# A change to a kernel

A Trainium2 kernel in Tile. Each change is traced through the code before it is run; then its result is given, and at the end why.

## The inputs

From the reference program:

~~~python
kernel_name = 'mk_macaron_d2_jaxref_r8_cc1d8a'
~~~

The reference program's inputs, by name, type and shape:

~~~text
L0_attn_in_features: float32 [8, 512, 128]
L0_attn_W_q: float32 [128, 128]
L0_attn_W_k: float32 [128, 128]
L0_attn_W_v: float32 [128, 128]
L0_attn_W_o: float32 [128, 128]
L0_ffn_router_w: float32 [128, 8]
L0_ffn_router_b: float32 [8]
L0_ffn_W1: float32 [8, 128, 512]
L0_ffn_b1: float32 [8, 512]
L0_ffn_W2: float32 [8, 512, 128]
L0_ffn_b2: float32 [8, 128]
L1_attn_rms_mix_w: float32 [128]
L1_attn_rms_ffn_w: float32 [128]
L1_attn_Wg: float32 [128, 128]
L1_attn_bg: float32 [128]
L1_attn_Wv: float32 [128, 128]
L1_attn_bv: float32 [128]
L1_attn_Wd: float32 [128, 128]
L1_attn_bd: float32 [128]
L1_attn_W_gate: float32 [384, 128]
L1_attn_W_up: float32 [384, 128]
L1_attn_W_out: float32 [128, 384]
L1_ffn_weight: float32 [128, 128]
L1_ffn_bias: float32 [128]
~~~

## The kernel

This version passes the check below.

~~~python
from contextlib import ExitStack
import concourse.bass as bass
import concourse.tile as tile
from concourse import mybir
from concourse.bass import ts
from concourse._compat import with_exitstack
F32 = mybir.dt.float32
BF16 = mybir.dt.bfloat16
I32 = mybir.dt.int32
AF = mybir.ActivationFunctionType
ALU = mybir.AluOpType
AX = mybir.AxisListType
PSUM = bass.MemoryType.PSUM
P = 128
S = 512
NT = S // P
NE = 8
NFC = 4
NH, DK = 16, 8
NR = 4
FB = 32
NGF = 3
C_ID, C_WT, C_MASK, C_ONE, C_ALL = 0, 128, 160, 164, 168
V_MIX, V_FFN, V_BG, V_BV, V_BD, V_BQ = range(6)
@with_exitstack
def kernel_body(
    ctx: ExitStack,
    tc: tile.TileContext,
    x: bass.AP,
    w1: bass.AP,
    b1: bass.AP,
    w2: bass.AP,
    b2: bass.AP,
    rw: bass.AP,
    rb: bass.AP,
    wattn: bass.AP,
    wmix: bass.AP,
    wout: bass.AP,
    vecs: bass.AP,
    wq8: bass.AP,
    consts: bass.AP,
    rope: bass.AP,
    consts_bf: bass.AP,
    sel: bass.AP,
    out: bass.AP,
    stages: int = 6,
):
    nc = tc.nc
    nb = x.shape[1] // S
    scale = 1.0 / float(DK) ** 0.5
    cpool = ctx.enter_context(tc.tile_pool(name="const", bufs=1))
    xpool = ctx.enter_context(tc.tile_pool(name="xs", bufs=1))
    wk = ctx.enter_context(tc.tile_pool(name="wk", bufs=2))
    small = ctx.enter_context(tc.tile_pool(name="small", bufs=4))
    p_big = ctx.enter_context(tc.tile_pool(name="p_big", bufs=2, space=PSUM))
    p_acc = ctx.enter_context(tc.tile_pool(name="p_acc", bufs=2, space=PSUM))
    p_sm = ctx.enter_context(tc.tile_pool(name="p_sm", bufs=2, space=PSUM))
    X = []
    for b in range(nb):
        xt = xpool.tile([P, S], F32, tag=f"x{b}", name=f"x{b}")
        X.append(xt)
    def const(name, ap, dtype=F32):
        t = cpool.tile(list(ap.shape), dtype, tag=name, name=name)
        nc.sync.dma_start(out=t, in_=ap)
        return t
    nc.sync.dma_start(out=X[0], in_=x[:, ts(0, S)])
    cst = const("cst", consts)
    rw_s = const("rw_s", rw)
    rb_s = cpool.tile([P, NE], F32, tag="rb_s", name="rb_s")
    nc.sync.dma_start(out=rb_s, in_=rb.partition_broadcast(P))
    sel_s = const("sel_s", sel)
    b1_s = const("b1_s", b1)
    b2_s = const("b2_s", b2)
    w1_s, w2_s = [], []
    for e in range(NE):
        a = cpool.tile([P, NFC * P], F32, tag=f"w1_{e}", name=f"w1_{e}")
        nc.sync.dma_start(out=a, in_=w1[e])
        w1_s.append(a)
        a = cpool.tile([P, NFC, P], F32, tag=f"w2_{e}", name=f"w2_{e}")
        nc.scalar.dma_start(out=a, in_=w2[e].rearrange("(c p) d -> p c d", p=P))
        w2_s.append(a)
    for b in range(1, nb):
        nc.sync.dma_start(out=X[b], in_=x[:, ts(b, S)])
    rope_s = const("rope_s", rope)
    cbf = const("cbf", consts_bf, BF16)
    wattn_s = const("wattn_s", wattn)
    vec_s = const("vec_s", vecs)
    wq8_s = const("wq8_s", wq8)
    wmix_s = const("wmix_s", wmix)
    wout_s = const("wout_s", wout)
    cos, sin = rope_s[:, 0:S], rope_s[:, S : 2 * S]
    ident = cst[:, C_ID : C_ID + P]
    expert_rank = cst[:, C_WT : C_WT + NT * NE].rearrange("p (t e) -> p t e", e=NE)
    ident_bf, neg_nm, neg_mn = cbf[:, 0:P], cbf[:, P : 2 * P], cbf[:, 2 * P : 3 * P]
    wq_t, wqs_t, wk_t, wks_t, wv_t, wo_t = (wattn_s[:, ts(i, P)] for i in range(6))
    mean_w = cpool.tile([P, P], F32, tag="mean_w", name="mean_w")
    nc.gpsimd.memset(mean_w, 1.0 / P)
    mhalf = cpool.tile([P, NT], F32, tag="mhalf", name="mhalf")
    nc.gpsimd.memset(mhalf, -0.5)
    half_bq = cpool.tile([P, 1], F32, tag="half_bq", name="half_bq")
    nc.vector.tensor_scalar_mul(half_bq, vec_s[:, V_BQ : V_BQ + 1], 0.5)
    nstat = []
    for k in range(2):
        t = cpool.tile([P, NT, NR, P], F32, tag=f"nstat{k}", name=f"nstat{k}")
        nc.gpsimd.memset(t, 0.0)
        nstat.append(t)
    vpad = []
    for k in range(2):
        t = cpool.tile([P, NT * NH, 32], F32, tag=f"vpad{k}", name=f"vpad{k}")
        nc.gpsimd.memset(t, 0.0)
        nc.gpsimd.memset(t[:, :, DK : DK + 1], 1.0)
        vpad.append(t)
    def psum_row(name):
        return p_sm.tile([P, S], F32, tag="sm", name=name)
    def transposed(dst, src):
        nc.tensor.transpose(dst, src, ident)
    def rstd_rows(sq, eps, name):
        ms = psum_row(f"ms_{name}")
        for t in range(NT):
            nc.tensor.matmul(
                ms[:, t : t + 1], sq[:, ts(t, P)], mean_w[:, 0:1], start=True, stop=True
            )
        ve = small.tile([P, NT], F32, tag="ve", name=f"ve_{name}")
        nc.vector.tensor_scalar_add(ve, ms[:, 0:NT], eps)
        rs = small.tile([P, NT], F32, tag="rs", name=f"rs_{name}")
        nc.gpsimd.tensor_tensor(rs, ve, mhalf, ALU.pow)
        rows = psum_row(f"rr_{name}")
        for t in range(NT):
            nc.tensor.matmul(
                rows[:, ts(t, P)], rs[:, t : t + 1].to_broadcast([P, P]), ident,
                start=True, stop=True,
            )
        return rows
    def layernorm(b, name):
        mean = psum_row(f"mean_{name}")
        nc.tensor.matmul(mean, mean_w, X[b], start=True, stop=True)
        xc = wk.tile([P, S], F32, tag="xc", name=f"xc_{name}")
        nc.vector.tensor_tensor(xc, X[b], mean, ALU.subtract)
        sq = wk.tile([P, S], F32, tag="sq", name=f"sq_{name}")
        nc.scalar.activation(sq, xc, AF.Square)
        rows = rstd_rows(sq, 1e-5, name)
        u = wk.tile([P, S], F32, tag="u", name=f"u_{name}")
        nc.vector.tensor_tensor(u, xc, rows, ALU.mult)
        return u
    def bcast(t, n):
        return t.unsqueeze(2).to_broadcast([P, NT, n])
    def first_of_max(l, name):
        m = small.tile([P, NT], F32, tag="rt_m", name=f"m_{name}")
        nc.vector.tensor_reduce(m, l, AX.X, ALU.max)
        k = small.tile([P, NT, NE], F32, tag="rt_k", name=f"k_{name}")
        nc.vector.tensor_tensor(k, l, bcast(m, NE), ALU.is_equal)
        nc.vector.tensor_tensor(k, k, expert_rank, ALU.mult)
        km = small.tile([P, NT], F32, tag="rt_km", name=f"km_{name}")
        nc.vector.tensor_reduce(km, k, AX.X, ALU.max)
        oh = small.tile([P, NT, NE], F32, tag="rt_oh", name=f"oh_{name}")
        nc.vector.tensor_tensor(oh, expert_rank, bcast(km, NE), ALU.is_equal)
        return m, oh
    def moe_pre(b, s):
        name = f"{s}_{b}"
        u = layernorm(b, name)
        lp = psum_row(f"lp_{name}")
        for t in range(NT):
            nc.tensor.matmul(
                lp[:, ts(t, NE)], u[:, ts(t, P)], rw_s, start=True, stop=True
            )
        lg = small.tile([P, NT, NE], F32, tag="rt_l", name=f"lg_{name}")
        nc.vector.tensor_tensor(
            lg, lp[:, 0 : NT * NE].rearrange("p (t e) -> p t e", e=NE),
            rb_s.unsqueeze(1).to_broadcast([P, NT, NE]), ALU.add,
        )
        m1, oh1 = first_of_max(lg, f"a{name}")
        l2 = small.tile([P, NT, NE], F32, tag="rt_l", name=f"l2_{name}")
        nc.vector.scalar_tensor_tensor(l2, oh1, -3.0e38, lg, ALU.mult, ALU.add)
        m2, oh2 = first_of_max(l2, f"b{name}")
        ex = small.tile([P, NT], F32, tag="rt_e", name=f"ex_{name}")
        nc.vector.tensor_tensor(ex, m2, m1, ALU.subtract)
        nc.scalar.activation(ex, ex, AF.Exp)
        g1 = small.tile([P, NT], F32, tag="rt_g1", name=f"g1_{name}")
        nc.vector.tensor_scalar_add(g1, ex, 1.0)
        nc.vector.reciprocal(g1, g1)
        g2 = small.tile([P, NT], F32, tag="rt_g2", name=f"g2_{name}")
        nc.vector.tensor_tensor(g2, ex, g1, ALU.mult)
        nc.vector.tensor_tensor(oh1, oh1, bcast(g1, NE), ALU.mult)
        nc.vector.tensor_tensor(oh2, oh2, bcast(g2, NE), ALU.mult)
        c = small.tile([P, NT, NE], F32, tag="rt_c", name=f"c_{name}")
        nc.vector.tensor_tensor(c, oh1, oh2, ALU.add)
        cp = psum_row(f"cp_{name}")
        for t in range(NT):
            nc.tensor.matmul(
                cp[0:NE, ts(t, P)], c[:, t, :], ident, start=True, stop=True
            )
        ct = wk.tile([NE, S], F32, tag="ct", name=f"ct_{name}")
        nc.scalar.copy(ct, cp[0:NE, :])
        return u, ct
    def moe_main(b, s, state, hook):
        name = f"{s}_{b}"
        u, ct = state
        acc = p_acc.tile([P, S], F32, tag="acc", name=f"acc_{name}")
        nc.tensor.matmul(acc, b2_s, ct, start=True, stop=False)
        pend = None
        def second(e, hs):
            for fc in range(NFC):
                nc.tensor.matmul(
                    acc, w2_s[e][:, fc, :], hs[:, fc, :],
                    start=False, stop=(e == NE - 1 and fc == NFC - 1),
                )
        for e in range(NE):
            cb = psum_row(f"cb_{name}_{e}")
            nc.tensor.matmul(cb, sel_s[:, ts(e, P)], ct, start=True, stop=True)
            hs = wk.tile([P, NFC, S], F32, tag="hs", name=f"hs_{name}_{e}")
            for f2 in range(NFC // 2):
                hp = p_big.tile([P, 2, S], F32, tag="big", name=f"hp_{name}_{e}_{f2}")
                for k in range(2):
                    fc = 2 * f2 + k
                    nc.tensor.matmul(
                        hp[:, k, :], w1_s[e][:, ts(fc, P)], u, start=True, stop=True
                    )
                    hr = wk.tile([P, S], F32, tag="hr", name=f"hr_{name}_{e}_{fc}", bufs=3)
                    i = e * NFC + fc
                    nc.scalar.activation(hr, hp[:, k, :], AF.Relu, bias=b1_s[:, i : i + 1])
                    nc.vector.tensor_tensor(hs[:, fc, :], hr, cb, ALU.mult)
            if pend is not None:
                second(*pend)
            pend = (e, hs)
            if e == 2:
                hook()
        second(*pend)
        nc.vector.scalar_tensor_tensor(X[b], acc, 0.5, X[b], ALU.mult, ALU.add)
    def attn_pre(b, s):
        u = layernorm(b, f"{s}_{b}")
        def roped(w_a, w_b, n):
            pa = p_big.tile([P, 2, S], F32, tag="big", name=f"pp_{n}_{b}")
            nc.tensor.matmul(pa[:, 0, :], w_a, u, start=True, stop=True)
            nc.tensor.matmul(pa[:, 1, :], w_b, u, start=True, stop=True)
            ta = wk.tile([P, S], F32, tag="b0", name=f"ta_{n}_{b}")
            nc.vector.tensor_tensor(ta, pa[:, 0, :], cos, ALU.mult)
            tb = wk.tile([P, S], F32, tag="b1", name=f"tb_{n}_{b}")
            nc.vector.tensor_tensor(tb, pa[:, 1, :], sin, ALU.mult)
            nc.gpsimd.tensor_tensor(ta, ta, tb, ALU.add)
            return ta
        q, k = roped(wq_t, wqs_t, "q"), roped(wk_t, wks_t, "k")
        qm, km = [], []
        for r in range(NR):
            sr = (r + 1) % NR
            t = wk.tile([P, S], F32, tag=f"a{r}", name=f"qm{r}_{b}")
            nc.scalar.activation(t, q, AF.Copy, scale=cst[:, C_MASK + r : C_MASK + r + 1])
            qm.append(t)
            t = wk.tile([P, S], F32, tag=f"a{NR + r}", name=f"km{r}_{b}")
            nc.vector.tensor_scalar(
                t, k, cst[:, C_MASK + r : C_MASK + r + 1], cst[:, C_ONE + sr : C_ONE + sr + 1],
                ALU.mult, ALU.add,
            )
            km.append(t)
        vp = psum_row(f"vp_{b}")
        for t in range(NT):
            nc.tensor.matmul(vp[:, ts(t, P)], u[:, ts(t, P)], wv_t, start=True, stop=True)
        v = vpad[b % 2]
        nc.scalar.copy(v[:, :, 0:DK], vp.rearrange("p (a d) -> p a d", d=DK))
        return qm, km, v
    def attn_main(b, s, state, hook):
        qm, km, v = state
        ns = nstat[b % 2]
        hd = wk.tile([P, NT, P], F32, tag="hd", name=f"hd_{b}")
        hd5 = hd.rearrange("p t (j r d) -> p t j r d", j=4, r=NR)
        def maxima(r):
            c0 = DK * ((r + 1) % NR)
            for i in range(NT):
                n = (i + 1) * P
                for jp in range(2):
                    sc = p_big.tile([P, 2, S], F32, tag="big", name=f"sa_{b}_{r}_{i}_{jp}")
                    for k in range(2):
                        q = slice(32 * (2 * jp + k), 32 * (2 * jp + k) + 32)
                        nc.tensor.matmul(
                            sc[:, k, 0:n], qm[r][q, ts(i, P)], km[r][q, 0:n],
                            start=True, stop=False,
                        )
                    for k in range(2):
                        nc.tensor.matmul(
                            sc[:, k, n - P : n], ident_bf, neg_nm, start=False, stop=True
                        )
                    at = 64 * jp + c0
                    nc.vector.tensor_reduce(
                        ns[:, i, r, at : at + 33 : 32], sc[:, :, 0:n], AX.X, ALU.max,
                        negate=True,
                    )
            st = psum_row(f"st_{b}_{r}")
            for i in range(NT):
                transposed(st[:, ts(i, P)], ns[:, i, r, :])
            qa = wk.tile([P, S], F32, tag="c0", name=f"qa_{b}_{r}")
            nc.vector.tensor_tensor(qa, qm[r], st, ALU.add)
            return qa
        def weigh(r, qa):
            av = p_acc.tile([P, S], F32, tag="acc", name=f"av_{b}_{r}")
            pend = []
            def values(m, jp, pm):
                n = S - m * P
                for k in range(2):
                    j = 2 * jp + k
                    nc.tensor.matmul(
                        av[32 * j : 32 * j + 32, m * P :],
                        v[:, m * NH + NR * j + r, :],
                        pm[:, k, 0:n],
                        start=(m == 0), stop=(m == NT - 1),
                    )
            for jp in range(2):
                for m in range(NT):
                    n = S - m * P
                    sc = p_big.tile([P, 2, S], F32, tag="big", name=f"sb_{b}_{r}_{jp}_{m}")
                    for k in range(2):
                        q = slice(32 * (2 * jp + k), 32 * (2 * jp + k) + 32)
                        nc.tensor.matmul(
                            sc[:, k, 0:n], km[r][q, ts(m, P)], qa[q, m * P :],
                            start=True, stop=False,
                        )
                    for k in range(2):
                        nc.tensor.matmul(
                            sc[:, k, 0:P], ident_bf, neg_mn, start=False, stop=True
                        )
                    pm = wk.tile([P, 2, S], F32, tag="pm", name=f"pm_{b}_{r}_{jp}_{m}", bufs=4)
                    nc.scalar.activation(pm[:, :, 0:n], sc[:, :, 0:n], AF.Exp, scale=scale)
                    pend.append((m, jp, pm))
                    if len(pend) > 1:
                        values(*pend.pop(0))
            values(*pend.pop(0))
            avs = wk.tile([P, S], F32, tag="b0", name=f"avs_{b}_{r}")
            nc.scalar.copy(avs, av)
            avt = psum_row(f"avt_{b}_{r}")
            for t in range(NT):
                transposed(avt[:, ts(t, P)], avs[:, ts(t, P)])
            av4 = avt.rearrange("p (t j d) -> p t j d", t=NT, j=4)
            rd = small.tile([P, NT, 4, 1], F32, tag="rd", name=f"rd_{b}_{r}")
            nc.vector.reciprocal(rd, av4[:, :, :, DK : DK + 1])
            nc.vector.tensor_tensor(
                hd5[:, :, :, r, :], av4[:, :, :, 0:DK],
                rd.to_broadcast([P, NT, 4, DK]), ALU.mult,
            )
        pend = None
        for r in range(NR):
            qa = maxima(r)
            if pend is not None:
                weigh(*pend)
            pend = (r, qa)
            if r == 1:
                hook()
        weigh(*pend)
        hp = psum_row(f"hp_{b}")
        for t in range(NT):
            transposed(hp[:, ts(t, P)], hd[:, t, :])
        ht = wk.tile([P, S], F32, tag="b1", name=f"ht_{b}")
        nc.scalar.copy(ht, hp)
        y = psum_row(f"y_{b}")
        nc.tensor.matmul(y, wo_t, ht, start=True, stop=True)
        nc.vector.tensor_tensor(X[b], X[b], y, ALU.add)
    def quantized(src, g, name):
        am = small.tile([P, 16], F32, tag="q_am", name=f"am_{name}")[:, 0:g]
        nc.vector.tensor_reduce(am, src, AX.X, ALU.max, apply_absolute_value=True)
        sc = small.tile([P, 16], F32, tag="q_sc", name=f"sc_{name}")[:, 0:g]
        nc.vector.tensor_scalar(sc, am, 1.0 / 7.5, 1e-30, ALU.mult, ALU.max)
        rs = small.tile([P, 16], F32, tag="q_rs", name=f"rs_{name}")[:, 0:g]
        nc.vector.reciprocal(rs, sc)
        nsc = small.tile([P, 16], F32, tag="q_ns", name=f"nsc_{name}")[:, 0:g]
        nc.vector.tensor_scalar_mul(nsc, sc, -1.0)
        def work(k, dtype=F32):
            t = wk.tile([P, 16, FB], dtype, tag=f"a{k}", name=f"q{k}_{name}")
            return t[:, 0:g, :]
        def along(t):
            return t.unsqueeze(2).to_broadcast([P, g, FB])
        y = work(0)
        nc.gpsimd.tensor_tensor(y, src, along(rs), ALU.mult)
        iz, iv = work(1, I32), work(2, I32)
        nc.vector.tensor_scalar(
            iz, y.bitcast(I32), 0x7F800000, 0x7F800000, ALU.bitwise_xor, ALU.bitwise_and
        )
        nc.vector.tensor_scalar(iz, iz, 0x40000000, 0x01000000, ALU.min, ALU.add)
        nc.vector.tensor_scalar(iv, iz, -1.0, 0x7F000000, ALU.mult, ALU.add)
        z = work(3)
        nc.vector.tensor_tensor(z, y, iz.bitcast(F32), ALU.mult)
        r, d = work(4), work(5)
        big = 1.5 * 2.0**23
        nc.vector.tensor_scalar(r, z, big, big, ALU.add, ALU.subtract)
        nc.gpsimd.tensor_tensor(d, r, z, ALU.subtract)
        nc.vector.scalar_tensor_tensor(r, d, 0.5, r, ALU.is_ge, ALU.subtract)
        nc.vector.tensor_tensor(z, r, iv.bitcast(F32), ALU.mult)
        nc.gpsimd.tensor_tensor(y, z, along(nsc), ALU.mult)
        return y
    wd = quantized(wq8_s.rearrange("p (g k) -> p g k", k=FB), P // FB, "w")
    wdp = psum_row("wdp")
    transposed(wdp[:, 0:P], wd.rearrange("p g k -> p (g k)"))
    wd_t = cpool.tile([P, P], F32, tag="wd_t", name="wd_t")
    nc.scalar.copy(wd_t, wdp[:, 0:P])
    def fp6_pre(b, s):
        return layernorm(b, f"{s}_{b}")
    def fp6_main(b, s, u, hook):
        name = f"{s}_{b}"
        ut = wk.tile([P, S], F32, tag="b0", name=f"ut_{name}")
        nc.vector.transpose(ut, u)
        hook()
        xd = quantized(ut.rearrange("p (g k) -> p g k", k=FB), S // FB, name)
        xt = wk.tile([P, S], F32, tag="b1", name=f"xdt_{name}")
        nc.vector.transpose(xt, xd.rearrange("p g k -> p (g k)"))
        yp = psum_row(f"yp_{name}")
        nc.tensor.matmul(yp, wd_t, xt, start=True, stop=True)
        yh = wk.tile([P, S], F32, tag="c0", name=f"yh_{name}")
        nc.scalar.activation(yh, yp, AF.Identity, scale=0.5, bias=half_bq)
        nc.gpsimd.tensor_tensor(X[b], X[b], yh, ALU.add)
    def vec(i):
        return vec_s[:, i : i + 1]
    def rmsnorm(u, w, name):
        sq = wk.tile([P, S], F32, tag="sq", name=f"rsq_{name}")
        nc.scalar.activation(sq, u, AF.Square)
        rows = rstd_rows(sq, 1e-6, f"r{name}")
        xn = wk.tile([P, S], F32, tag="b0", name=f"xn_{name}")
        nc.vector.scalar_tensor_tensor(xn, u, w, rows, ALU.mult, ALU.mult)
        return xn
    def mix_pre(b, s):
        u = layernorm(b, f"{s}_{b}")
        return u, rmsnorm(u, vec(V_MIX), f"a{b}")
    def mix_main(b, s, state, hook):
        u, xn = state
        def gate(i, func, bias, n):
            pg = psum_row(f"pg{n}_{b}")
            nc.tensor.matmul(pg, wmix_s[:, ts(i, P)], xn, start=True, stop=True)
            t = wk.tile([P, S], F32, tag=f"a{i}", name=f"gt{n}_{b}")
            nc.scalar.activation(t, pg, func, bias=vec(bias))
            return t
        d = gate(2, AF.Sigmoid, V_BD, "d")
        g = gate(0, AF.Sigmoid, V_BG, "g")
        vv = gate(1, AF.Tanh, V_BV, "v")
        nc.vector.tensor_scalar(d, d, 0.998, 0.001, ALU.mult, ALU.add)
        nc.gpsimd.tensor_tensor(g, g, vv, ALU.mult)
        h = wk.tile([P, S], F32, tag="a3", name=f"scan_{b}")
        nc.vector.tensor_tensor_scan(h, d, g, 0.0, ALU.mult, ALU.add)
        nc.gpsimd.tensor_tensor(u, u, h, ALU.add)
        nc.gpsimd.tensor_tensor(X[b], X[b], u, ALU.add)
        hook()
        xf = rmsnorm(u, vec(V_FFN), f"b{b}")
        yo = p_acc.tile([P, S], F32, tag="acc", name=f"yo_{b}")
        for f in range(NGF):
            pg = p_big.tile([P, 2, S], F32, tag="big", name=f"gu_{b}_{f}")
            nc.tensor.matmul(pg[:, 0, :], wmix_s[:, ts(3 + f, P)], xf, start=True, stop=True)
            nc.tensor.matmul(pg[:, 1, :], wmix_s[:, ts(6 + f, P)], xf, start=True, stop=True)
            sg = wk.tile([P, S], F32, tag="a4", name=f"silu_{b}_{f}")
            nc.scalar.activation(sg, pg[:, 0, :], AF.Silu)
            nc.vector.tensor_tensor(sg, sg, pg[:, 1, :], ALU.mult)
            nc.tensor.matmul(
                yo, wout_s[:, f, :], sg, start=(f == 0), stop=(f == NGF - 1)
            )
        nc.vector.tensor_tensor(X[b], X[b], yo, ALU.add)
    layers = [
        (moe_pre, moe_main), (attn_pre, attn_main), (moe_pre, moe_main),
        (fp6_pre, fp6_main), (mix_pre, mix_main), (fp6_pre, fp6_main),
    ][:stages]
    work = [(s, b) for s in range(len(layers)) for b in range(nb)]
    states = {0: layers[0][0](0, 0)}
    for n, (s, b) in enumerate(work):
        def hook(n=n + 1):
            if n < len(work):
                s2, b2 = work[n]
                states[n] = layers[s2][0](b2, s2)
        layers[s][1](b, s, states.pop(n), hook)
        if s == len(layers) - 1:
            nc.sync.dma_start(out=out[:, ts(b, S)], in_=X[b])
def _constants():
    import ml_dtypes
    import numpy as np
    pos = np.minimum(np.arange(S), 255).astype(np.float32)
    theta = np.float32(10000.0) ** (-2.0 * np.arange(DK // 2, dtype=np.float32) / np.float32(DK))
    ang = pos[None, :] * theta.astype(np.float32)[:, None]
    p = np.arange(P)
    pair = (p % DK) // 2
    c = np.zeros((P, C_ALL), np.float32)
    sign = np.where(p % 2 == 0, -1, 1)[:, None]
    rope = np.concatenate([np.cos(ang)[pair], np.sin(ang)[pair] * sign], axis=1)
    c[:, C_ID : C_ID + P] = np.eye(P)
    c[:, C_WT : C_WT + NT * NE] = np.tile(NE - np.arange(NE), NT)
    for r in range(NR):
        c[:, C_MASK + r] = (p % 32) // DK == r
        c[:, C_ONE + r] = p % 32 == DK * r
    bf = np.zeros((P, 3 * P), np.float32)
    bf[:, 0:P] = np.eye(P)
    bf[:, P : 2 * P] = np.where(p[None, :] > p[:, None], -(2.0**100), 0)
    bf[:, 2 * P :] = np.where(p[:, None] > p[None, :], -(2.0**100), 0)
    sel = np.zeros((NE, NE * P), np.float32)
    for e in range(NE):
        sel[e, e * P : (e + 1) * P] = 1
    return c, rope.astype(np.float32), bf.astype(ml_dtypes.bfloat16), sel
def kernel(**inputs):
    import numpy as np
    import concourse.bacc as bacc
    from concourse.bass_utils import run_bass_kernel_spmd
    a = {k: np.asarray(v) for k, v in inputs.items()}
    x = a["L0_attn_in_features"]
    nb = x.shape[0]
    swap = np.arange(P) ^ 1
    wq, wk, wv, wo = (a[f"L0_attn_W_{n}"] for n in "qkvo")
    c, rope, cbf, sel = _constants()
    vecs = ["L1_attn_rms_mix_w", "L1_attn_rms_ffn_w", "L1_attn_bg", "L1_attn_bv", "L1_attn_bd", "L1_ffn_bias"]
    mix = ["L1_attn_Wg", "L1_attn_Wv", "L1_attn_Wd", "L1_attn_W_gate", "L1_attn_W_up"]
    given = {
        "x": x.reshape(nb * S, P).T,
        "w1": a["L0_ffn_W1"],
        "b1": a["L0_ffn_b1"].reshape(NE * NFC, P).T,
        "w2": a["L0_ffn_W2"],
        "b2": a["L0_ffn_b2"],
        "rw": a["L0_ffn_router_w"],
        "rb": a["L0_ffn_router_b"],
        "wattn": np.concatenate([wq.T, wq[swap].T, wk.T, wk[swap].T, wv.T, wo.T], axis=1),
        "wmix": np.concatenate([a[n].T for n in mix], axis=1),
        "wout": a["L1_attn_W_out"].T.reshape(NGF, P, P).transpose(1, 0, 2),
        "vecs": np.stack([a[n] for n in vecs], axis=1),
        "wq8": a["L1_ffn_weight"],
        "consts": c,
        "rope": rope,
        "consts_bf": cbf,
        "sel": sel,
    }
    nc = bacc.Bacc("TRN2", target_bir_lowering=False, num_devices=1)
    arrays, args = {}, []
    for name, v in given.items():
        v = np.ascontiguousarray(v)
        arrays[f"in_{name}"] = v
        dt = mybir.dt.from_np(v.dtype)
        args.append(nc.dram_tensor(f"in_{name}", v.shape, dt, kind="ExternalInput").ap())
    args.append(nc.dram_tensor("out_x", (P, nb * S), F32, kind="ExternalOutput").ap())
    with tile.TileContext(nc) as tc:
        kernel_body(tc, *args)
    r = run_bass_kernel_spmd(nc, [arrays], core_ids=[0])
    return np.ascontiguousarray(r.results[0]["out_x"].T).reshape(nb, S, P)
~~~

## The check

Each version is built for the chip and then run in the instruction-level simulator with its race detector on. The run must end, and the outputs must be finite and agree with the reference within bounds. A version can fail by a data race, a semaphore race, a deadlock, NaN or inf, wrong values, a read of memory that it has not written, or a refusal by the build. The simulator fills memory that was never written with NaN and refuses most reads of bytes that still belong to an earlier tile. Tile gives a tile its slot at its first write; tiles of one tag take their slots in the order in which the code first writes them, while other ready work may be reordered; a deadlock over slots is found when the kernel is built. The race detector takes semaphore waits and drains, with what follows from them, as order. Queue order serves between TensorE's matmuls and transposes, except in the row-tile case below; on another engine it does not order a compute instruction's write after an earlier compute instruction's read, whatever the distance. It also counts as data races, when nothing orders them, two engines on one PSUM bank and 32-partition quadrant, reads included; two matmuls from different row tiles of one tiling mode into one bank and quadrant; and two Pool instructions in which different Q7 cores both read or both write the same 16 partitions, the cores being counted from each operand's start partition. A wait on an engine's compute instruction covers its earlier compute instructions. Most reads of SBUF or PSUM bytes last written under another tensor's name are refused, padding included.

## Change 1, to the kernel above

~~~diff
--- before.py
+++ after.py
@@ -20,7 +20,7 @@
 NR = 4
 FB = 32
 NGF = 3
-C_ID, C_WT, C_MASK, C_ONE, C_ALL = 0, 128, 160, 164, 168
+C_ID, C_WT, C_MASK, C_HEAD, C_ALL = 0, 128, 160, 164, 196
 V_MIX, V_FFN, V_BG, V_BV, V_BD, V_BQ = range(6)
 @with_exitstack
 def kernel_body(
@@ -232,46 +232,43 @@
             pa = p_big.tile([P, 2, S], F32, tag="big", name=f"pp_{n}_{b}")
             nc.tensor.matmul(pa[:, 0, :], w_a, u, start=True, stop=True)
             nc.tensor.matmul(pa[:, 1, :], w_b, u, start=True, stop=True)
-            ta = wk.tile([P, S], F32, tag="b0", name=f"ta_{n}_{b}")
+            ta = wk.tile([P, S], F32, tag=f"rope_{n}", name=f"ta_{n}_{b}")
             nc.vector.tensor_tensor(ta, pa[:, 0, :], cos, ALU.mult)
             tb = wk.tile([P, S], F32, tag="b1", name=f"tb_{n}_{b}")
             nc.vector.tensor_tensor(tb, pa[:, 1, :], sin, ALU.mult)
             nc.gpsimd.tensor_tensor(ta, ta, tb, ALU.add)
             return ta
         q, k = roped(wq_t, wqs_t, "q"), roped(wk_t, wks_t, "k")
-        qm, km = [], []
-        for r in range(NR):
-            sr = (r + 1) % NR
-            t = wk.tile([P, S], F32, tag=f"a{r}", name=f"qm{r}_{b}")
-            nc.scalar.activation(t, q, AF.Copy, scale=cst[:, C_MASK + r : C_MASK + r + 1])
-            qm.append(t)
-            t = wk.tile([P, S], F32, tag=f"a{NR + r}", name=f"km{r}_{b}")
-            nc.vector.tensor_scalar(
-                t, k, cst[:, C_MASK + r : C_MASK + r + 1], cst[:, C_ONE + sr : C_ONE + sr + 1],
-                ALU.mult, ALU.add,
-            )
-            km.append(t)
         vp = psum_row(f"vp_{b}")
         for t in range(NT):
             nc.tensor.matmul(vp[:, ts(t, P)], u[:, ts(t, P)], wv_t, start=True, stop=True)
         v = vpad[b % 2]
         nc.scalar.copy(v[:, :, 0:DK], vp.rearrange("p (a d) -> p a d", d=DK))
-        return qm, km, v
+        return q, k, v
     def attn_main(b, s, state, hook):
-        qm, km, v = state
+        q, kk, v = state
         ns = nstat[b % 2]
         hd = wk.tile([P, NT, P], F32, tag="hd", name=f"hd_{b}")
         hd5 = hd.rearrange("p t (j r d) -> p t j r d", j=4, r=NR)
         def maxima(r):
             c0 = DK * ((r + 1) % NR)
+            qm = wk.tile([P, S], F32, tag="a4", name=f"qm_{b}_{r}")
+            nc.scalar.activation(qm, q, AF.Copy, scale=cst[:, C_MASK + r : C_MASK + r + 1])
+            km = []
+            for j in range(4):
+                c = C_HEAD + 2 * (NR * j + r)
+                t = wk.tile([P, S], F32, tag=f"a{j}", name=f"km_{b}_{r}_{j}")
+                nc.gpsimd.tensor_scalar(
+                    t, kk, cst[:, c : c + 1], cst[:, c + 1 : c + 2], ALU.mult, ALU.add
+                )
+                km.append(t)
             for i in range(NT):
                 n = (i + 1) * P
                 for jp in range(2):
                     sc = p_big.tile([P, 2, S], F32, tag="big", name=f"sa_{b}_{r}_{i}_{jp}")
                     for k in range(2):
-                        q = slice(32 * (2 * jp + k), 32 * (2 * jp + k) + 32)
                         nc.tensor.matmul(
-                            sc[:, k, 0:n], qm[r][q, ts(i, P)], km[r][q, 0:n],
+                            sc[:, k, 0:n], qm[:, ts(i, P)], km[2 * jp + k][:, 0:n],
                             start=True, stop=False,
                         )
                     for k in range(2):
@@ -287,9 +284,9 @@
             for i in range(NT):
                 transposed(st[:, ts(i, P)], ns[:, i, r, :])
             qa = wk.tile([P, S], F32, tag="c0", name=f"qa_{b}_{r}")
-            nc.vector.tensor_tensor(qa, qm[r], st, ALU.add)
-            return qa
-        def weigh(r, qa):
+            nc.vector.tensor_tensor(qa, qm, st, ALU.add)
+            return km, qa
+        def weigh(r, km, qa):
             av = p_acc.tile([P, S], F32, tag="acc", name=f"av_{b}_{r}")
             pend = []
             def values(m, jp, pm):
@@ -307,9 +304,8 @@
                     n = S - m * P
                     sc = p_big.tile([P, 2, S], F32, tag="big", name=f"sb_{b}_{r}_{jp}_{m}")
                     for k in range(2):
-                        q = slice(32 * (2 * jp + k), 32 * (2 * jp + k) + 32)
                         nc.tensor.matmul(
-                            sc[:, k, 0:n], km[r][q, ts(m, P)], qa[q, m * P :],
+                            sc[:, k, 0:n], km[2 * jp + k][:, ts(m, P)], qa[:, m * P :],
                             start=True, stop=False,
                         )
                     for k in range(2):
@@ -336,10 +332,10 @@
             )
         pend = None
         for r in range(NR):
-            qa = maxima(r)
+            km, qa = maxima(r)
             if pend is not None:
                 weigh(*pend)
-            pend = (r, qa)
+            pend = (r, km, qa)
             if r == 1:
                 hook()
         weigh(*pend)
@@ -475,7 +471,10 @@
     c[:, C_WT : C_WT + NT * NE] = np.tile(NE - np.arange(NE), NT)
     for r in range(NR):
         c[:, C_MASK + r] = (p % 32) // DK == r
-        c[:, C_ONE + r] = p % 32 == DK * r
+        for j in range(4):
+            h = NR * j + r
+            c[:, C_HEAD + 2 * h] = p // DK == h
+            c[:, C_HEAD + 2 * h + 1] = p == 32 * j + DK * ((r + 1) % NR)
     bf = np.zeros((P, 3 * P), np.float32)
     bf[:, 0:P] = np.eye(P)
     bf[:, P : 2 * P] = np.where(p[None, :] > p[:, None], -(2.0**100), 0)
~~~

### Trace

1. The diff, hunk by hunk.
   - Constants: `C_ONE` goes, `C_HEAD` = 164 arrives, `C_ALL` becomes 196.
   - `attn_pre`: `ta` moves from tag `b0` to `rope_q`/`rope_k`; the eight masked tiles on `a0`..`a7` are removed; it returns `q, k, v`.
   - `maxima`: builds `qm` (tag `a4`, ScalarE) and four `km` (tags `a0`..`a3`, GpSimd); its score matmuls contract over 128 partitions instead of 32.
   - `qa` is formed from the local `qm`; `weigh` takes `km` as an argument, and its score matmuls also use 128 partitions.
   - The driver loop carries `(r, km, qa)`.
   - `_constants`: fills 32 head columns instead of four one-columns.

2. Constant columns. `c = C_HEAD + 2 * (NR * j + r)` gives 164 for j=0, r=0; for j=1, r=2 it gives 164+12 = 176; for j=3, r=3 it gives 194, with `c + 1` = 195. `C_ALL` = 196, so the last column exists. The host writes `C_HEAD + 2 * h` with the same h. The `cst` tile takes its shape from the array, and its load covers all columns under that name. The mask columns stay at 160..163. No printed line still uses `C_ONE`. Indices agree.

3. Does a 128-row contraction still give one head? `qm` keeps rows with `(p % 32) // DK == r`, so four heads, one in each 32-row group. `km[j]` is multiplied by `p // DK == h`. For j=1, r=2, h=6, it keeps rows 48..55, and `qm` has the matching q rows there. Every other k row is zero, save the added one at `32 * j + DK * ((r + 1) % NR)` = 32+24 = 56. In `qm`, row 56 has (56%32)//8 = 3, which is not 2, so it is zero. The score is head 6 alone. For r=3, j=3 the kept rows are 120..127 and the one sits at 96, where the mask for r=3 is zero. Right in both cases.

4. Does the subtracted maximum reach the right head in `weigh`? `c0 = DK * ((r + 1) % NR)` and `at = 64 * jp + c0`, with step 32, so k picks column 32*(2jp+k)+c0 of `ns`. After the transpose that is row 32j+c0 of `st`. For j=1, r=2 it is row 56, exactly the one-row of `km[1]`. The maxima of the other three heads sit at rows 24, 88 and 120; `km[1]` is zero there because 24//8 = 3, 88//8 = 11 and 120//8 = 15 are not 6. The rest of `ns[:, i, r, :]` holds the memset zeros, since only these columns are written for that r. So `qa` adds minus the maximum once per head, and finite values times zero add nothing. The arithmetic is that of the old 32-row form.

5. Names and closures. In `maxima`, `q` is now the tile from `q, kk, v = state`; the old slice assignments to `q` are gone from both inner functions, so no local shadows it. `for k in range(2)` cannot harm `kk`. `km` is assigned within `maxima` and is a parameter in `weigh`. The returned `k` in `attn_pre` is not overwritten by its loop over t. Bindings hold.

6. Slots of `km`, `qm` and `qa`, all with bufs=2. r=0 takes slot 0 of `a0`..`a3`, `a4` and `c0`; r=1 takes slot 1; `weigh(0)` follows. At r=2 the new `km` needs slot 0, whose last readers are the matmuls of `weigh(0)`, written earlier. r=3 waits likewise for `weigh(1)`. `qm` is last read by its own `qa` add, so `a4` frees sooner. Could the Pool queue wait on something behind it? Its order is km(0), km(1), the rope adds of the hook when one comes, km(2), km(3). `weigh(0)` needs no later Pool instruction. No cycle forms.

7. Slots of `rope_q`/`rope_k`. `q` and `kk` of b are read until `maxima(3)`, while the hook after r==1 writes those of b+1. Two slots hold exactly b and b+1. The pair for b+2 is written in the hook of b+1, after all of b's readers in the code. For b=0 the writer is the hook in the last `moe_main` of the first layer. Had `ta` stayed on `b0`, `avs` would have been a rival; it is now left to its own tag. `tb` and `ht` on `b1` are unchanged.

8. Other users of `a0`..`a5`: the weight `quantized` runs before any attention layer, and `fp6_main` and `mix_main` come later in the code. The attention hook writes no a-tag tile now. Every tile on these tags is 2 KiB per partition, and each is wholly written before its reads.

9. Space. `a6` and `a7` had no other user and go: 2 tags × 2 × 2048 = 8192 bytes freed. `rope_q` and `rope_k` add 2 × 2 × 2048 = 8192. `cst` grows from 672 to 784 bytes. The fixed pools add up to about 195,400 bytes, and each X tile adds 2048; usable is about 212,800. As the earlier version fits, nb is at most 8, which gives about 211,780 and leaves about 1,000 bytes. The 112 bytes fit even there.

10. New operands. The Pool `tensor_scalar` reads `kk` and two fp32 `[P, 1]` columns in SBUF and writes SBUF, so no PSUM is touched. All operands start at partition 0, so each Q7 core keeps its own 16 partitions. `kk` was written by the earlier Pool add, on the same cores, and Tile tracks the dependence. The Trainium skill has no rule against these pointer scalars on GpSimd.

11. PSUM. `sc[:, k, 0:n]` starts at n = 128, 256, 384, 512 columns, one bank for each k. The first matmul has `start=True`, the mask matmul adds to the same bank. Bits are cleared per bank and quadrant (the Trainium skill, "PSUM — Partial Sum Buffer"), so k=0 and k=1 do not disturb each other. All these matmuls now use the whole array, so row tiles no longer occur in the score banks.

12. Weighing. No fault was followed to an end. The riskiest new access is `km` of r=2 reusing the slot of r=0; it is closed by `weigh(*pend)` standing before the next `maxima`. The values rest on row 32j+c0, which matches in `ns` and `C_HEAD`. The forecast is that the version passes; a small doubt is left on the Pool `tensor_scalar` at build.

Verdict before the run: it passes the check (chance of passing: 90 in 100).

### Result

The version passed the check.

## Why change 1 passed

A near version deadlocked:

~~~text
DeadlockException: Deadlock detected!
Tile qm_1_1_3119 (needed by I-3120, InstActivation from kernel.py::256) is waiting for a slot of tag 'a4' of pool 'wk' (bufs=2); all of that tag's slots are held by qm_0_3_2812, qm_1_0_3054.
Tile avs_0_1_2802 (needed by I-2803, InstTensorCopy from kernel.py::322) is waiting for a slot of tag 'b0' of pool 'wk' (bufs=2); all of that tag's slots are held by ta_k_1_2653, ta_q_1_2645.
Tile km_1_1_0_3121 (needed by I-3122, InstTensorScalarPtr from kernel.py::261) is waiting for a slot of tag 'a0' of pool 'wk' (bufs=2); all of that tag's slots are held by km_0_3_0_2814, km_1_0_0_3056.
[cut]
~~~

From that version to this one:

~~~diff
--- before.py
+++ after.py
@@ -233,5 +233,5 @@
             nc.tensor.matmul(pa[:, 0, :], w_a, u, start=True, stop=True)
             nc.tensor.matmul(pa[:, 1, :], w_b, u, start=True, stop=True)
-            ta = wk.tile([P, S], F32, tag="b0", name=f"ta_{n}_{b}")
+            ta = wk.tile([P, S], F32, tag=f"rope_{n}", name=f"ta_{n}_{b}")
             nc.vector.tensor_tensor(ta, pa[:, 0, :], cos, ALU.mult)
             tb = wk.tile([P, S], F32, tag="b1", name=f"tb_{n}_{b}")
~~~

The easiest place to break is the lifetime of `q` and `kk`. They used to die in `attn_pre`, where the masked copies were made. Now `maxima` reads them through r=3, while `hook()` after `if r == 1:` already forms the next block's pair. The line that keeps this right is `tag=f"rope_{n}"`: with bufs=2, each rope tag holds block b and block b+1, and `avs` no longer meets either.

The near version differs only there, with `ta` on `b0`. Its message says `avs_0_1` waits for `b0`, whose slots are held by `ta_k_1` and `ta_q_1`. Those need all of block 1's `maxima`, yet `qm_1_1` and `km_1_1_0` wait behind `qm_0_3` and `km_0_3_0`. The message is cut, but the code closes the ring: `st_0_3` comes after `avt_0_1` on tag `sm`, and `avt_0_1` is made from `avs_0_1`. So `qa_0_3` is not formed, and neither `qm_0_3` nor `km_0_3_0` is released. The message reports who waits and who holds; the rules behind it are that a tile holds its slot until all its accessors are done, and that tiles of one tag take their slots in the order in which the code first writes them.

Values hold because row 32j+c0 of `st` meets the single one in `km[j]`, and the other heads' maxima meet zeros.

On a chip. No chip run of this version is shown, and a pass in the simulator leaves that open.

The trace in hindsight. Step 7 decided it, naming `avs` as the rival of `ta` on `b0`; steps 3 and 4 carried the values.

Step 8 is false in "wholly written before its reads": the weight call has g = P // FB = 4, so 4 of 16 groups, 512 of 2048 bytes, are written. Only that part is read, so no harm follows.

Step 6's Pool order is incomplete: "the rope adds of the hook" are preceded by the layernorm's `nc.gpsimd.tensor_tensor(rs, ve, mhalf, ALU.pow)`.

Step 7's "its own tag" is also wrong: `b0` still carries `xn` and `ut`.

The pass settles the doubt about building the Pool `tensor_scalar`, and that space suffices. Step 9 did not need the block count: it bounded it at 8 from the fit of the earlier version.

To carry over. When a change makes a tile live on across a hook that prefetches the next block, check who else writes its tag between that hook and the tile's last reader. Here two slots of a private tag per rope tile were enough.
